# A change to a kernel

A Trainium2 kernel in raw Bass. Each change is traced through the code before it is run; then its result is given, and at the end why.

## The inputs

The reference program's inputs, by name, type and shape:

~~~text
L0_attn_x: float32 [8, 1024, 256]
L0_attn_w_attn: float32 [256, 768]
L0_attn_w_proj: float32 [256, 256]
L0_ffn_router_weight: float32 [64, 256]
L0_ffn_expert_bias: float32 [64]
L0_ffn_w1: float32 [64, 256, 128]
L0_ffn_w2: float32 [64, 128, 256]
L0_ffn_sw1: float32 [512, 256]
L0_ffn_sw2: float32 [256, 512]
L1_attn_W_qkv: float32 [256, 768]
L1_attn_b_qkv: float32 [768]
L1_attn_W_out: float32 [256, 256]
L1_attn_b_out: float32 [256]
L1_ffn_router_w: float32 [256, 8]
L1_ffn_router_bias: float32 []
L1_ffn_gate_w: float32 [8, 256, 128]
L1_ffn_up_w: float32 [8, 256, 128]
L1_ffn_down_w: float32 [8, 128, 256]
L1_ffn_s_gate_w: float32 [256, 512]
L1_ffn_s_up_w: float32 [256, 512]
L1_ffn_s_down_w: float32 [512, 256]
~~~

## The kernel

This version passes the check below. Parts that the changes do not touch are left out, as marked.

~~~python
import concourse.bass as bass
from concourse import mybir
from contextlib import ExitStack
fp32 = mybir.dt.float32
f32r = mybir.dt.float32r
bf16 = mybir.dt.bfloat16
i32 = mybir.dt.int32
ALU = mybir.AluOpType
ACT = mybir.ActivationFunctionType
AX = mybir.AxisListType
B, T, C = 8, 1024, 256
N = B * T
NH, HD = 16, 16
P = 128
KC = C // P
BLK = 512
TPB = BLK // P
# ... lines 18 to 26 left out
def take(eng, *pairs):
    for sem, n in pairs:
        eng.sem_inc(sem, -n)
# ... lines 30 to 32 left out
    def sb(self, name, shape, dt=fp32):
        return self.ctx.enter_context(self.nc.sbuf_tensor(f"{self.name}_{name}", shape, dt))
    def ps(self, name, shape, dt=fp32):
        return self.ctx.enter_context(self.nc.psum_tensor(f"{self.name}_{name}", shape, dt))
    def sem(self, name):
        self.sems.append(self.nc.alloc_semaphore(f"{self.name}_{name}"))
        return self.sems[-1]
# ... lines 40 to 58 left out
def phase_qkv(nc, x_d, w_d, qh_d, ql_d, kh_d, kl_d, v_d):
    with Phase(nc, "qkv") as ph:
# ... lines 61 to 69 left out
        rs = ph.sb("rs", [P, TPB])
        xn = ph.sb("xn", [P, TPB, C])
        xh = ph.sb("xh", [P, 2, KC, BLK], f32r)
        xl = ph.sb("xl", [P, 2, KC, BLK], f32r)
# ... lines 74 to 84 left out
        x_loaded = [ph.sem(f"x_loaded{j}") for j in range(2)]
# ... lines 86 to 88 left out
        xn_ready = ph.sem("xn_ready")
        xn_turned = ph.sem("xn_turned")
        xh_ready = ph.sem("xh_ready")
        xl_ready = ph.sem("xl_ready")
# ... lines 93 to 105 left out
        with nc.Block() as block:
            @block.sync
            def _(e):
                def load(b, j):
                    e.dma_start(x[:, j], x_v[b, j]).then_inc(x_loaded[j], 16)
# ... lines 111 to 132 left out
            def _(e):
# ... lines 134 to 140 left out
                with e.Fori(0, 2 * B):
                    e.wait_ge(var_ready, 1)
                    e.tensor_tensor(rs[:], ve[:], mhalf[:], ALU.pow).then_inc(rstd_ready, 1)
                    take(e, (var_ready, 1))
            @block.vector
            def _(e):
                step = Chain(e, dve_chain)
                e.wait_ge(w_loaded, 16)
                step(e.tensor_scalar(wf[:, :, 0:C], wf[:, :, 0:C], HD ** -0.5, None, ALU.mult))
# ... lines 150 to 152 left out
                def stages(a, b):
                    if a is not None:
                        j = a[1]
                        e.wait_ge(x_loaded[j], 16)
                        variance(e, step, x[:, j], st, mv, ve, var_ready)
                        e.wait_ge(rstd_ready, 1)
                        for t in range(TPB):
                            e.tensor_scalar(xn[:, t], x[:, j, t], mv[:, t, 0:1], rs[:, t:t + 1],
                                            ALU.subtract, ALU.mult).then_inc(xn_ready, 1)
                        take(e, (x_loaded[j], 16), (rstd_ready, 1))
# ... lines 163 to 169 left out
                    if a is not None:
# ... lines 171 to 173 left out
                        e.tensor_tensor(xl[:, a[1]], t_ps[:], xh[:, a[1]].bitcast(fp32), ALU.subtract
                                        ).then_inc(xl_ready, 1)
# ... lines 176 to 179 left out
            def _(e):
# ... lines 181 to 183 left out
                def stages(a, b):
# ... lines 185 to 190 left out
                    if a is not None:
                        e.wait_ge(xn_turned, 1)
                        e.activation(xh[:, a[1]], t_ps[:], ACT.Copy).then_inc(xh_ready, 1)
                        take(e, (xn_turned, 1))
# ... lines 195 to 203 left out
            def _(e):
# ... lines 205 to 207 left out
                def stages(a, b):
                    if b is not None:
                        j = b[1]
                        e.wait_ge(xl_ready, 1)
                        e.wait_ge(qk_read, 1)
                        for c in range(4):
                            cols = slice(c * P, (c + 1) * P)
                            product(e, qk[:, c], (lambda k: wh[:, k, cols], lambda k: wl[:, k, cols]),
                                    (lambda k: xh[:, j, k], lambda k: xl[:, j, k]), KC).then_inc(qk_ready, 1)
                        take(e, (xl_ready, 1), (qk_read, 1))
                    if a is not None:
                        for t in range(TPB):
                            e.wait_ge(xn_ready, t + 1)
                            for k in range(KC):
                                i = e.transpose(t_ps[:, k, t * P:(t + 1) * P], xn[:, t, k * P:(k + 1) * P], ident[:])
                        i.then_inc(xn_turned, 1)
                        take(e, (xn_ready, TPB))
                    if b is not None:
                        e.wait_ge(v_read, 1)
                        for t in range(TPB):
                            cols = slice(t * P, (t + 1) * P)
                            i = product(e, vp[:, t], (lambda k: xh[:, j, k, cols], lambda k: xl[:, j, k, cols]),
# ... lines 230 to 233 left out
def phase_softmax_attention(nc, qh_d, ql_d, kh_d, kl_d, v_d, o_d):
# ... lines 235 to 240 left out
    with Phase(nc, "att") as ph:
# ... lines 242 to 317 left out
        with nc.Block() as block:
# ... lines 319 to 389 left out
            def _(e):
# ... lines 391 to 399 left out
                with e.Fori(0, G):
                    for n in range(NPC):
# ... lines 402 to 407 left out
                        else:
                            e.reduce_max(mx[:, h, at, q:q + 1], m_ps[:, n % MBUF, 0:w], AX.X).then_inc(m_free, 1)
# ... lines 410 to 416 left out
            def _(e):
                def maxima():
                    e.wait_ge(maxt_ready, 1)
                    e.activation(nmt[:], e_ps[0:32, 0, 1, BLK - P:BLK], ACT.Copy, scale=-1.0).then_inc(nmt_ready, 1)
# ... lines 421 to 426 left out
                def group(first, more):
                    for s, (u, ps) in enumerate(steps):
# ... lines 429 to 440 left out
                        e.activation(out, src, ACT.Exp).then_inc(exp_done, 1)
# ... lines 442 to 458 left out
            def _(e):
# ... lines 460 to 478 left out
                def scores(j, s):
# ... lines 480 to 523 left out
                def group(j, first, more, more2):
                    i, u = FROM, -LAG
                    for s in range(NS):
# ... lines 527 to 533 left out
                        scores(j, s)
# ... lines 535 to 562 left out
        self.eng, self.sem, self.n = eng, sem, 0
# ... lines 564 to 581 left out
    step(e.affine_select(out=ident[:], in_=ident[:], compare_op=ALU.not_equal, fill=1.0, base=0,
                         pattern=[[-1, ident.shape[0]]], channel_multiplier=1))
# ... lines 584 to 601 left out
def scaling(e, mv, rs, nmr, rstd_ready, signal):
    e.wait_ge(rstd_ready, 1)
    e.scalar_tensor_tensor(nmr[:], mv[:, :, 0], -1.0, rs[:], ALU.mult, ALU.mult).then_inc(signal, 1)
    take(e, (rstd_ready, 1))
def phase_project_route(nc, layer, o_d, rden_d, x_d, wp_d, rw_d, rb_d, yb_d, xo_d, xh_d, xl_d, xg_d, rt_d):
    E, K, NB = (E0, K0, E0) if layer == 0 else (E1, K1, 1)
    with Phase(nc, f"prj{layer}") as ph:
# ... lines 609 to 611 left out
        rbias = ph.sb("rbias", [P, NB])
# ... lines 613 to 624 left out
        rs = ph.sb("rs", [P, 2, TPB])
        nmr = ph.sb("nmr", [P, 2, TPB])
        yn = ph.sb("yn", [P, TPB, C])
        xo = ph.sb("xo", [P, 2, TPB, C])
# ... lines 629 to 635 stand in the diff
        pick = ph.sb("pick", [P, TPB, 8])
        mask = ph.sb("mask", [P, TPB, E])
        ssum = ph.sb("ssum", [P, TPB])
        rt = ph.sb("rt", [E, 2, BLK])
        t_ps = ph.ps("t_ps", [P, KC, BLK])
        y_ps = ph.ps("y_ps", [P, TPB, C])
        l_ps = ph.ps("l_ps", [P, TPB, E])
        r_ps = ph.ps("r_ps", [E, BLK])
        if layer == 1:
            ybias = ph.sb("ybias", [P, C])
            y = ph.sb("y", [P, TPB, C])
            ls = ph.sb("ls", [P, TPB, E])
            lmax = ph.sb("lmax", [P, TPB])
            shifted = ph.sem("shifted")
# ... lines 650 to 656 left out
        x_loaded = [ph.sem(f"x_loaded{j}") for j in range(2)]
# ... lines 658 to 666 left out
        yvar_ready = ph.sem("yvar_ready")
        yrstd_ready = ph.sem("yrstd_ready")
        y_scale = ph.sem("y_scale")
        yn_ready = ph.sem("yn_ready")
# ... lines 671 to 673 left out
        x_scale = ph.sem("x_scale")
        xn_ready = ph.sem("xn_ready")
        xn_turned = ph.sem("xn_turned")
        xh_ready = ph.sem("xh_ready")
        xl_ready = ph.sem("xl_ready")
        xhl_relayed = ph.sem("xhl_relayed")
        logits = ph.sem("logits")
        scores = ph.sem("scores")
        choice_ready = ph.sem("choice_ready")
# ... lines 683 to 691 stand in the diff
        def turned(d):
            return d.rearrange("(b c p) (j t) -> b j p c t", b=B, p=P, j=2)
        o_heads = o_d.rearrange("(b k h r) (j t) -> b j k h r t", b=B, k=KC, r=32, j=2)
        rden_heads = rden_d.rearrange("(b k h r) (j t) -> b j k h r t", b=B, k=KC, r=1, j=2)
        den_rows = o_d.rearrange("(b h r) (s t) -> b r h s t", b=B, r=32, t=P)
        rden_rows = rden_d.rearrange("(b h) (s t) -> b h s t", b=B, t=P)
        r_rows = rt_d.rearrange("e (b j t) -> b j e t", b=B, j=2)
        with nc.Block() as block:
            @block.sync
            def _(e):
                def load_o(b, j):
                    for k in range(KC):
                        heads = o_heads[b, j, k]
                        e.dma_start(o[:, j, k], heads[:, 0:HD]).then_inc(o_loaded[j], 16)
                        e.dma_start(rden[:, j, k], rden_heads[b, j, k].broadcast_to((NH // KC, HD, BLK))
                                    ).then_inc(o_loaded[j], 16)
# ... lines 708 to 736 stand in the diff
                e.dma_start(wf[:, :, C:C + E], rw_d).then_inc(w_loaded, 16)
                e.dma_start(rbias[:], rb_d.rearrange("(o n) -> o n", o=1).broadcast_to((P, NB))).then_inc(w_loaded, 16)
                if layer == 1:
                    e.dma_start(ybias[:], yb_d.rearrange("(o n) -> o n", o=1).broadcast_to((P, C))
                                ).then_inc(w_loaded, 16)
                for j in range(2):
                    load_x(0, j)
# ... lines 744 to 754 left out
            def _(e):
# ... lines 756 to 760 left out
                def stages(a, b, c, d):
                    if c is not None:
                        e.wait_ge(xvar_ready, 1)
                        e.tensor_tensor(rs[:, 1], ve[:, 1], mhalf[:], ALU.pow).then_inc(xrstd_ready, 1)
                        take(e, (xvar_ready, 1))
                    if b is not None:
                        e.wait_ge(yvar_ready, 1)
# ... lines 768 to 776 stand in the diff
                step = Chain(e, dve_chain)
                e.wait_ge(den_loaded[0], 16)
                e.reciprocal(den[:, 0], den[:, 0]).then_inc(rden_ready[0], 1)
                e.wait_ge(den_loaded[1], 16 * (B - 1))
                e.reciprocal(den[:, 1:B], den[:, 1:B]).then_inc(rden_ready[1], 1)
                e.wait_ge(w_loaded, 48 if layer == 0 else 64)
                split_weights(e, step, wf, wh, wl)
                step(e.memset(sb[:, :, E:E + 8 - K], 3e38))
                step(e.memset(pick[:, :, K:8], 3e38))
                e.sem_inc(pe_consts, 1)
# ... lines 787 to 792 stand in the diff
                    e.wait_ge(y_ready, 1)
                    if layer == 1:
                        step(e.tensor_tensor(y[:], y_ps[:], ybias[:].unsqueeze(1).broadcast_to((P, TPB, C)), ALU.add))
                    variance(e, step, y, st[:, 0], mv[:, 0], ve[:, 0], yvar_ready)
                    take(e, (y_ready, 1))
                def divide(j):
                    e.wait_ge(o_loaded[j], 4 * 16)
                    e.tensor_tensor(att[:], o[:, j], rden[:, j], ALU.mult).then_inc(att_ready, 1)
                    take(e, (o_loaded[j], 4 * 16))
                def softmax_shift():
                    e.wait_ge(logits, 1)
                    step(e.reduce_max(lmax[:], l_ps[:], AX.X))
# ... lines 805 to 817 stand in the diff
                    step.settle()
                    step(e.tensor_copy(pick[:, :, 0:K], top[:, :, 0:K]))
                    for t in range(TPB):
                        e.match_replace(rep[:, t], pick[:, t], sb[:, t], -3e38)
                    step.settle()
                    choice = e.tensor_scalar(mask[:], rep[:, :, 0:E], -1e38, None, ALU.is_lt)
                    if layer == 0:
                        choice.then_inc(choice_ready, 1)
                        step.settle()
                    else:
# ... lines 828 to 839 stand in the diff
                        residual(c[1])
                    if b is not None:
                        projected()
                    if c is not None:
                        scaling(e, mv[:, 1], rs[:, 1], nmr[:, 1], xrstd_ready, x_scale)
                    if a is not None:
                        divide(a[1])
                    if layer == 1 and d is not None:
                        softmax_shift()
# ... lines 849 to 855 stand in the diff
                        take(e, (ah_ready, 1))
                    if c is not None:
                        e.wait_ge(xh_ready, 1)
                        e.tensor_tensor(xl[:, c[1]], t_ps[:], xh[:, c[1]].bitcast(fp32), ALU.subtract
                                        ).then_inc(xl_ready, 1)
                        take(e, (xh_ready, 1))
                    if d is not None:
                        weigh(d[1])
                    step.close()
                pipeline(e, stages, 4)
# ... lines 866 to 874 stand in the diff
                        e.wait_ge(x_scale, 1)
                        for t in range(TPB):
# ... lines 877 to 891 stand in the diff
                        e.activation(ah[:], att[:], ACT.Copy).then_inc(ah_ready, 1)
# ... lines 893 to 916 stand in the diff
            def _(e):
                e.wait_ge(pe_consts, 2)
                e.sem_inc(y_free, 1)
# ... lines 920 to 925 left out
                def stages(a, b, c, d):
                    if b is not None:
# ... lines 928 to 930 left out
                            cols = slice(t * P, (t + 1) * P)
                            i = product(e, y_ps[:, t], (lambda k: ah[:, k, cols], lambda k: al[:, k, cols]),
                                        (lambda k: wh[:, k, 0:C], lambda k: wl[:, k, 0:C]), KC)
# ... lines 934 to 946 stand in the diff
                    if d is not None:
                        e.wait_ge(choice_ready, 1)
                        for t in range(TPB):
                            i = e.transpose(r_ps[:, t * P:(t + 1) * P], mask[:, t], ident[:])
# ... lines 951 to 954 left out
def phase_shared_and_slots(nc, xh_d, xl_d, s1_d, s2_d, mt_d, acc0_d, acc1_d, xg_d, slots):
    HALF = N // 2
    ROUNDS = CAP // 8
    with Phase(nc, "shf") as ph:
# ... lines 959 to 965 left out
        xh = ph.sb("xh", [P, 2, KC, BLK], f32r)
        xl = ph.sb("xl", [P, 2, KC, BLK], f32r)
# ... lines 968 to 1005 left out
        def turned(d):
            return d.rearrange("(b c p) (j t) -> b j p c t", b=B, p=P, j=2)
# ... lines 1008 to 1010 left out
        with nc.Block() as block:
            @block.sync
            def _(e):
                def load(b, j):
                    e.dma_start(xh[:, j].bitcast(fp32), turned(xh_d)[b, j]).then_inc(loaded[j], 16)
                    e.dma_start(xl[:, j].bitcast(fp32), turned(xl_d)[b, j]).then_inc(loaded[j], 16)
# ... lines 1017 to 1067 left out
            def _(e):
# ... lines 1069 to 1075 left out
                step(e.tensor_tensor(key[:], key[:], early[:], ALU.mult))
# ... lines 1077 to 1081 left out
                step(e.tensor_scalar(first[:], val[0:E0], 0.0, float(HALF), ALU.is_gt, ALU.mult))
# ... lines 1083 to 1089 left out
                step(e.tensor_tensor(both[:, 0], both[:, 0], slot_no[:], ALU.mult))
                step(e.tensor_scalar(first[:], first[:], -1.0, float(N), ALU.mult, ALU.add))
# ... lines 1092 to 1131 left out
            def _(e):
                def hidden(j):
                    e.wait_ge(loaded[j], 32)
                    for f in range(NF):
                        e.wait_ge(h_free, f + 1)
                        cols = slice(f * P, (f + 1) * P)
                        product(e, h_ps[:, f], (lambda k: w1h[:, k, cols], lambda k: w1l[:, k, cols]),
                                (lambda k: xh[:, j, k], lambda k: xl[:, j, k]), KC).then_inc(h_ready, 1)
# ... lines 1140 to 1162 left out
def phase_experts(nc, slots, xg_d, w1_d, w2_d, acc0_d, acc1_d):
# ... lines 1164 to 1166 left out
    with Phase(nc, "exp") as ph:
# ... lines 1168 to 1193 left out
        with nc.Block() as block:
# ... lines 1195 to 1234 left out
            def _(e):
                def pair(n, s, turn):
# ... lines 1237 to 1240 left out
                    for j in range(2):
                        e.wait_ge(y_ready, j + 1)
                        e.tensor_scalar(y[:, 2 * s + j], y_ps[:, j, 0:C], xs[:, 2 * s + j, C + 2 * n + j:C + 2 * n + j + 1],
                                        None, ALU.mult).then_inc(out_ready, 1)
# ... lines 1245 to 1279 left out
def phase_linear_qkv(nc, x1_d, acc0_d, acc1_d, w_d, bqk_d, bv_d, x2_d, fq_d, fk_d, fkt_d, v_d):
    FE = 1e-4
    with Phase(nc, "lqk") as ph:
# ... lines 1283 to 1298 left out
        rs = ph.sb("rs", [P, 2, TPB])
        nmr = ph.sb("nmr", [P, 2, TPB])
        xn = ph.sb("xn", [P, TPB, C])
        xh = ph.sb("xh", [P, 2, KC, BLK], f32r)
        xl = ph.sb("xl", [P, 2, KC, BLK], f32r)
# ... lines 1304 to 1318 left out
        x_loaded = [ph.sem(f"x_loaded{j}") for j in range(2)]
        inputs_used = ph.sem("inputs_used")
        sum_ready = ph.sem("sum_ready")
        yvar_ready = ph.sem("yvar_ready")
        yrstd_ready = ph.sem("yrstd_ready")
        y_scale = ph.sem("y_scale")
        yn_ready = ph.sem("yn_ready")
        xvar_ready = ph.sem("xvar_ready")
        xrstd_ready = ph.sem("xrstd_ready")
        x_scale = ph.sem("x_scale")
        xn_ready = ph.sem("xn_ready")
        xn_turned = ph.sem("xn_turned")
        xh_ready = ph.sem("xh_ready")
        xl_ready = ph.sem("xl_ready")
# ... lines 1333 to 1342 left out
        def tiles(d):
            return d.rearrange("(b j t p) c -> b j p t c", j=2, t=TPB, p=P)
        def turned(d):
            return d.rearrange("(b c p) (j t) -> b j p c t", b=B, p=P, j=2)
        kt_v = fkt_d.rearrange("(b f j t p) c -> b j f p t c", b=B, f=2, j=2, t=TPB)
        v_v = v_d.rearrange("(b f j t p) c -> b j f p t c", b=B, f=2, j=2, t=TPB)
        with nc.Block() as block:
            @block.sync
            def _(e):
                def load(b, j):
                    e.dma_start(a0[:, j], tiles(acc0_d[0:N])[b, j]).then_inc(a_loaded[j], 16)
                    e.dma_start(a1[:, j], tiles(acc1_d[0:N])[b, j]).then_inc(a_loaded[j], 16)
                    e.dma_start(x1[:, j], tiles(x1_d)[b, j]).then_inc(x_loaded[j], 16)
                def stages(a, b, c):
                    if b is not None:
                        j = b[1]
                        e.wait_ge(inputs_used, 1)
                        e.dma_start(tiles(x2_d)[b[0], j], x2[:, j]).then_inc(x2_stored[j], 16)
# ... lines 1361 to 1363 left out
                    if c is not None:
# ... lines 1365 to 1370 left out
                        for d, k in ((fq_d, 0), (fk_d, 2)):
                            e.dma_start(turned(d)[c[0], j], phi[:, j, k:k + 2]).then_inc(stored[j], 16)
# ... lines 1373 to 1377 left out
                e.dma_start(bv[:], bv_d.rearrange("(o n) -> o n", o=1).broadcast_to((P, C))).then_inc(w_loaded, 16)
# ... lines 1379 to 1382 left out
            def _(e):
# ... lines 1384 to 1390 left out
                def stages(a, b, c):
# ... lines 1392 to 1396 left out
                    if b is not None:
                        e.wait_ge(xvar_ready, 1)
                        e.tensor_tensor(rs[:, 1], ve[:, 1], mhalf[:], ALU.pow).then_inc(xrstd_ready, 1)
                        take(e, (xvar_ready, 1))
                    if a is not None:
                        e.wait_ge(yvar_ready, 1)
                        e.tensor_tensor(rs[:, 0], ve[:, 0], mhalf[:], ALU.pow).then_inc(yrstd_ready, 1)
                        take(e, (yvar_ready, 1))
                pipeline(e, stages, 3)
            @block.vector
            def _(e):
                step = Chain(e, dve_chain)
                e.wait_ge(w_loaded, 48)
                step(e.tensor_scalar(wf[:, :, 0:C], wf[:, :, 0:C], HD ** -0.5, None, ALU.mult))
                step(e.tensor_scalar(bqk[:, 0:2], bqk[:, 0:2], HD ** -0.5, None, ALU.mult))
# ... lines 1412 to 1417 left out
                def stages(a, b, c):
                    if b is not None:
                        j = b[1]
                        e.wait_ge(x_loaded[j], 16)
                        e.wait_ge(yn_ready, 1)
# ... lines 1423 to 1425 left out
                        take(e, (x_loaded[j], 16), (yn_ready, 1))
                    if a is not None:
                        e.wait_ge(sum_ready, 1)
                        variance(e, step, a0[:, a[1]], st[:, 0], mv[:, 0], ve[:, 0], yvar_ready)
                        take(e, (sum_ready, 1))
                    if b is not None:
                        scaling(e, mv[:, 1], rs[:, 1], nmr[:, 1], xrstd_ready, x_scale)
                    if a is not None:
                        scaling(e, mv[:, 0], rs[:, 0], nmr[:, 0], yrstd_ready, y_scale)
                    if c is not None:
# ... lines 1436 to 1447 left out
                        e.tensor_tensor(vo[:, j, :, :, 0:HD], vp[:].rearrange("p t (h d) -> p t h d", d=HD),
                                        bv[:].rearrange("p (h d) -> p h d", d=HD).unsqueeze(1)
                                        .broadcast_to((P, TPB, NH, HD)), ALU.add).then_inc(vo_ready, 1)
                        take(e, (exp_ready, 4), (v_ready, 1))
                    if b is not None:
                        e.wait_ge(xh_ready, 1)
                        e.tensor_tensor(xl[:, b[1]], t_ps[:], xh[:, b[1]].bitcast(fp32), ALU.subtract
                                        ).then_inc(xl_ready, 1)
# ... lines 1456 to 1459 left out
            def _(e):
# ... lines 1461 to 1464 left out
                def exponential(k):
                    e.wait_ge(qk_ready, k + 1)
                    e.activation(ex[:, k], qk[:, k], ACT.Exp, bias=bqk[:, k:k + 1]).then_inc(exp_ready, 1)
                def stages(a, b, c):
# ... lines 1469 to 1473 left out
                    if b is not None:
                        e.wait_ge(x_scale, 1)
                        for t in range(TPB):
                            e.activation(xn[:, t], x2[:, b[1], t], ACT.Identity, bias=nmr[:, 1, t:t + 1],
                                         scale=rs[:, 1, t:t + 1]).then_inc(xn_ready, 1)
                        take(e, (x_scale, 1))
# ... lines 1480 to 1482 left out
                    if a is not None:
                        j = a[1]
                        e.wait_ge(x2_stored[j], 16)
                        e.wait_ge(y_scale, 1)
                        for t in range(TPB):
                            i = e.activation(yn[:, t], a0[:, j, t], ACT.Identity, bias=nmr[:, 0, t:t + 1],
                                             scale=rs[:, 0, t:t + 1])
                        i.then_inc(yn_ready, 1)
                        take(e, (x2_stored[j], 16), (y_scale, 1))
                    if b is not None:
                        e.wait_ge(xn_turned, 1)
                        e.activation(xh[:, b[1]], t_ps[:], ACT.Copy).then_inc(xh_ready, 1)
                        take(e, (xn_turned, 1))
# ... lines 1496 to 1505 left out
            def _(e):
                e.wait_ge(pe_consts, 2)
                def stages(a, b, c):
                    if c is not None:
                        j = c[1]
                        e.wait_ge(xl_ready, 1)
                        for k in range(4):
                            cols = slice(k * P, (k + 1) * P)
                            product(e, qk[:, k], (lambda k: wh[:, k, cols], lambda k: wl[:, k, cols]),
                                    (lambda k: xh[:, j, k], lambda k: xl[:, j, k]), KC).then_inc(qk_ready, 1)
                        take(e, (xl_ready, 1))
                    if b is not None:
                        for t in range(TPB):
                            e.wait_ge(xn_ready, t + 1)
                            for k in range(KC):
                                i = e.transpose(t_ps[:, k, t * P:(t + 1) * P], xn[:, t, k * P:(k + 1) * P], ident[:])
                        i.then_inc(xn_turned, 1)
                        take(e, (xn_ready, TPB))
                    if c is not None:
                        for t in range(TPB):
                            cols = slice(t * P, (t + 1) * P)
                            i = product(e, vp[:, t], (lambda k: xh[:, j, k, cols], lambda k: xl[:, j, k, cols]),
                                        (lambda k: wh[:, k, 2 * C:3 * C], lambda k: wl[:, k, 2 * C:3 * C]), KC)
                        i.then_inc(v_ready, 1)
                    if c is not None:
                        if b is not None:
                            e.wait_ge(xl_ready, 1)
# ... lines 1533 to 1540 left out
def phase_linear_attention(nc, fq_d, fk_d, fkt_d, v_d, o_d):
    G, F, R, S = 2 * B, 8, 4, 2
    NBUF = 4
    RT, ST = P // R, P // S
    with Phase(nc, "lin") as ph:
# ... lines 1546 to 1581 left out
        with nc.Block() as block:
# ... lines 1583 to 1627 left out
            def _(e):
                e.wait_ge(sides_ready, 1)
                e.reduce_sum(side[:], own[:].rearrange("p (r n) -> p n r", n=2), AX.X).then_inc(sides_ready, 1)
# ... lines 1631 to 1638 left out
                def group(par, more):
                    for c in range(KB):
                        if c + 1 < KB or more:
                            low_masks(c + 1)
                        if c < KB - 1:
                            e.wait_ge(s_ready, c + 1)
                            e.tensor_tensor(state[:, par, :, 0:VW], s_ps[:], own[:].unsqueeze(2)
                                            .broadcast_to((P, F, VW)), ALU.mult).then_inc(state_ready, 1)
# ... lines 1647 to 1762 left out
def phase_project_ffn(nc, o_d, rden_d, x_d, wp_d, rw_d, rb_d, yb_d, x3_d, wt_d, weights, out_d):
    E, K = E1, K1
# ... lines 1765 to 1767 left out
    with Phase(nc, "fin") as ph:
# ... lines 1769 to 1778 left out
        rbias = ph.sb("rbias", [P, 1])
# ... lines 1780 to 1789 left out
        xo = ph.sb("xo", [P, TPB, C])
        x3 = ph.sb("x3", [P, TPB, C])
        xh = ph.sb("xh", [P, 2, KC, BLK], f32r)
        xl = ph.sb("xl", [P, 2, KC, BLK], f32r)
# ... lines 1794 to 1800 left out
        rs = ph.sb("rs", [P, 3, TPB])
        nmr = ph.sb("nmr", [P, 3, TPB])
        den = ph.sb("den", [P, B, P])
        ls = ph.sb("ls", [P, TPB, E])
        lmax = ph.sb("lmax", [P, TPB])
        sc = ph.sb("sc", [P, TPB, E])
        sb = ph.sb("sb", [P, TPB, E + 8 - K])
# ... lines 1808 to 1810 left out
        mask = ph.sb("mask", [P, TPB, E])
        ssum = ph.sb("ssum", [P, TPB])
        rt = ph.sb("rt", [E, BLK])
# ... lines 1814 to 1818 left out
        l_ps = w_ps[:, 0, 0:2 * TPB * E].rearrange("p (t e) -> p t e", e=2 * E)
# ... lines 1820 to 1837 left out
        yvar_ready = ph.sem("yvar_ready")
        yrstd_ready = ph.sem("yrstd_ready")
        y_scale = ph.sem("y_scale")
        yn_ready = ph.sem("yn_ready")
        x_loaded = ph.sem("x_loaded")
        xo_ready = ph.sem("xo_ready")
        xo_stored = ph.sem("xo_stored")
# ... lines 1845 to 1847 left out
        x_scale = ph.sem("x_scale")
        xn_ready = ph.sem("xn_ready")
        xn_turned = ph.sem("xn_turned")
        xh_ready = ph.sem("xh_ready")
        xl_ready = ph.sem("xl_ready")
        logits = ph.sem("logits")
        shifted = ph.sem("shifted")
        scores = ph.sem("scores")
        choice_ready = ph.sem("choice_ready")
        choice_turned = ph.sem("choice_turned")
        rt_ready = ph.sem("rt_ready")
# ... lines 1859 to 1878 left out
        def tiles(d):
            return d.rearrange("(b j t p) c -> b j p t c", j=2, t=TPB, p=P)
# ... lines 1881 to 1895 left out
        with nc.Block() as block:
            @block.sync
            def _(e):
# ... lines 1899 to 1904 left out
                def load_x(b, j):
                    e.dma_start(x[:], tiles(x_d)[b, j]).then_inc(x_loaded, 16)
# ... lines 1907 to 1910 left out
                def residual(b, j, load):
# ... lines 1912 to 1914 left out
                    e.dma_start(tiles(x3_d)[b, j], xo[:]).then_inc(xo_stored, 16)
                    take(e, (xo_ready, 1))
                def residual_kept():
                    e.wait_ge(xo_stored, 16)
                    e.sem_inc(xo_free, 1)
                    take(e, (xo_stored, 16))
                def route(b, j):
                    e.wait_ge(rt_ready, 1)
                    e.sem_inc(rt_relayed, 1)
                    e.dma_start(wt_rows[b, j], rt[:]).then_inc(rt_stored, 16)
# ... lines 1925 to 1930 left out
                def result(b, j):
                    e.wait_ge(out_ready, 1)
                    e.dma_start(tiles(out_d)[b, j], yf).then_inc(out_stored, 16)
# ... lines 1934 to 2005 left out
            def _(e):
# ... lines 2007 to 2044 left out
                def choose():
                    e.wait_ge(scores, 1)
                    step(e.reduce_sum(ssum[:], sc[:], AX.X))
                    step(e.reciprocal(ssum[:], ssum[:]))
                    step(e.tensor_tensor(sc[:], sc[:], ssum[:].unsqueeze(2).broadcast_to((P, TPB, E)), ALU.mult))
                    step(e.tensor_tensor(sb[:, :, 0:E], sc[:], rbias[:].unsqueeze(1).broadcast_to((P, TPB, E)),
                                         ALU.add))
                    for t in range(TPB):
                        e.max(top[:, t], sb[:, t, 0:E])
                    step.settle()
                    step(e.tensor_copy(pick[:, :, 0:K], top[:, :, 0:K]))
                    for t in range(TPB):
                        e.match_replace(rep[:, t], pick[:, t], sb[:, t], -3e38)
                    step.settle()
                    step(e.tensor_scalar(mask[:], rep[:, :, 0:E], -1e38, None, ALU.is_lt))
                    step(e.tensor_tensor(sc[:], sc[:], mask[:], ALU.mult))
                    step(e.reduce_sum(ssum[:], sc[:], AX.X))
                    step(e.tensor_scalar(ssum[:], ssum[:], 1e-20, None, ALU.add))
                    step(e.reciprocal(ssum[:], ssum[:]))
                    e.tensor_tensor(mask[:], sc[:], ssum[:].unsqueeze(2).broadcast_to((P, TPB, E)), ALU.mult
                                    ).then_inc(choice_ready, 1)
                    take(e, (scores, 1))
# ... lines 2067 to 2164 left out
            def _(e):
# ... lines 2166 to 2170 left out
                def normalise_y():
                    e.wait_ge(y_scale, 1)
                    for t in range(TPB):
                        i = e.activation(row[:, t], row[:, t], ACT.Identity, bias=nmr[:, 0, t:t + 1],
                                         scale=rs[:, 0, t:t + 1])
                    i.then_inc(yn_ready, 1)
                    take(e, (y_scale, 1))
                def normalise_x():
                    e.wait_ge(x_scale, 1)
                    for t in range(TPB):
                        e.activation(row[:, t], xo[:, t], ACT.Identity, bias=nmr[:, 1, t:t + 1],
                                     scale=rs[:, 1, t:t + 1]).then_inc(xn_ready, 1)
# ... lines 2183 to 2204 left out
                def normalise_result():
                    e.wait_ge(f_scale, 1)
                    for t in range(TPB):
                        i = e.activation(yf[:, t], yf[:, t], ACT.Identity, bias=nmr[:, 2, t:t + 1],
                                         scale=rs[:, 2, t:t + 1])
# ... lines 2210 to 2340 left out
def build(nc, x, w_attn, w_proj, router0, bias0, w1, w2, sw1, sw2, w_qkv, bqk, bv, w_out, b_out, router1, bias1,
# ... lines 2342 to 2362 left out
    weights = dram("weights", E1, N)
# ... lines 2364 to 2414 left out
~~~

## The check

Each version is built for the chip and then run in the instruction-level simulator with its race detector on. The run must end, and the outputs must be finite and agree with the reference within bounds. A version can fail by a data race, a semaphore race, a deadlock, NaN or inf, wrong values, a read of memory that it has not written, or a refusal by the build. The simulator fills memory that was never written with NaN and refuses most reads of bytes that still belong to an earlier tile.

## Change 1, to the kernel above

~~~diff
--- before.py
+++ after.py
@@ -629,7 +629,7 @@
         xn = ph.sb("xn", [P, 2, TPB, XW])
         xh = ph.sb("xh", [P, 2, KC, BLK], f32r)
         xl = ph.sb("xl", [P, 2, KC, BLK], f32r)
-        sc = ph.sb("sc", [P, TPB, E])
+        sc = ph.sb("sc", [P, 2, TPB, E])
         sb = ph.sb("sb", [P, TPB, E + 8 - K])
         rep = ph.sb("rep", [P, TPB, E + 8 - K])
         top = ph.sb("top", [P, TPB, 8])
@@ -683,9 +683,11 @@
         choice_turned = ph.sem("choice_turned")
         rt_ready = ph.sem("rt_ready")
         weights_ready = ph.sem("weights_ready")
+        xo_seen = ph.sem("xo_seen")
+        xo_stored = [ph.sem(f"xo_stored{j}") for j in range(2)]
         x_stored = [ph.sem(f"x_stored{j}") for j in range(2)]
         r_stored = [ph.sem(f"r_stored{j}") for j in range(2)]
-        X_STORES = 16 * 3
+        X_STORES = 16 * 2
         R_STORES = 16 * (2 if layer == 0 else 1)
         def tiles(d):
             return d.rearrange("(b j t p) c -> b j p t c", j=2, t=TPB, p=P)
@@ -708,29 +710,32 @@
                 def load_x(b, j):
                     e.dma_start(x[:, j], tiles(x_d)[b, j]).then_inc(x_loaded[j], 16)
                 def stages(a, b, c, d):
+                    if c is not None:
+                        j = c[1]
+                        e.wait_ge(xo_seen, 1)
+                        if a is not None:
+                            load_x(a[0], a[1])
+                        e.dma_start(tiles(xo_d)[c[0], j], xo[:, j]).then_inc(xo_stored[j], 16)
+                        take(e, (xo_seen, 1))
+                    if d is not None:
+                        j = d[1]
+                        e.wait_ge(xhl_relayed, 1)
+                        e.dma_start(turned(xh_d)[d[0], j], xh[:, j].bitcast(fp32)).then_inc(x_stored[j], 16)
+                        e.dma_start(turned(xl_d)[d[0], j], xl[:, j].bitcast(fp32)).then_inc(x_stored[j], 16)
+                        take(e, (xhl_relayed, 1))
                     if a is not None:
                         e.wait_ge(o_free, 1)
                         if not final(a):
                             load_o(a[0] + 1, a[1])
                         take(e, (o_free, 1))
                     if d is not None:
+                        e.wait_ge(rt_ready, 1)
+                        e.dma_start(r_rows[d[0], d[1]], rt[:, d[1]]).then_inc(r_stored[d[1]], 16)
+                        take(e, (rt_ready, 1))
                         if layer == 0:
                             e.wait_ge(weights_ready, 1)
                             e.dma_start(tiles(xg_d[0:N])[d[0], d[1]], xn[:, d[1]]).then_inc(r_stored[d[1]], 16)
                             take(e, (weights_ready, 1))
-                        e.wait_ge(rt_ready, 1)
-                        e.dma_start(r_rows[d[0], d[1]], rt[:, d[1]]).then_inc(r_stored[d[1]], 16)
-                        take(e, (rt_ready, 1))
-                    if c is not None:
-                        j = c[1]
-                        e.wait_ge(xl_ready, 1)
-                        e.sem_inc(xhl_relayed, 1)
-                        e.dma_start(turned(xh_d)[c[0], j], xh[:, j].bitcast(fp32)).then_inc(x_stored[j], 16)
-                        e.dma_start(turned(xl_d)[c[0], j], xl[:, j].bitcast(fp32)).then_inc(x_stored[j], 16)
-                        e.dma_start(tiles(xo_d)[c[0], j], xo[:, j]).then_inc(x_stored[j], 16)
-                        if a is not None:
-                            load_x(a[0], a[1])
-                        take(e, (xl_ready, 1))
                 for b in range(B):
                     e.dma_start(den[:, b], den_rows[b, HD]).then_inc(den_loaded[min(b, 1)], 16)
                 e.dma_start(wf[:, :, 0:C], wp_d).then_inc(w_loaded, 16)
@@ -768,9 +773,10 @@
                         e.tensor_tensor(rs[:, 0], ve[:, 0], mhalf[:], ALU.pow).then_inc(yrstd_ready, 1)
                         j = b[1]
                         e.wait_ge(x_loaded[j], 16)
+                        e.wait_ge(xo_stored[j], 16)
                         e.wait_ge(yn_ready, 1)
                         e.tensor_tensor(xo[:, j], x[:, j], yn[:], ALU.add).then_inc(xo_ready, 1)
-                        take(e, (yvar_ready, 1), (x_loaded[j], 16), (yn_ready, 1))
+                        take(e, (yvar_ready, 1), (x_loaded[j], 16), (xo_stored[j], 16), (yn_ready, 1))
                 pipeline(e, stages, 4)
             @block.vector
             def _(e):
@@ -787,6 +793,7 @@
                 step.close()
                 def residual(j):
                     e.wait_ge(xo_ready, 1)
+                    e.sem_inc(xo_seen, 1)
                     variance(e, step, xo[:, j], st[:, 1], mv[:, 1], ve[:, 1], xvar_ready)
                     take(e, (xo_ready, 1))
                 def projected():
@@ -805,13 +812,13 @@
                     e.tensor_tensor(ls[:], l_ps[:], lmax[:].unsqueeze(2).broadcast_to((P, TPB, E)), ALU.subtract
                                     ).then_inc(shifted, 1)
                     take(e, (logits, 1))
-                def choose():
+                def choose(j):
                     e.wait_ge(scores, 1)
                     if layer == 1:
-                        step(e.reduce_sum(ssum[:], sc[:], AX.X))
+                        step(e.reduce_sum(ssum[:], sc[:, j], AX.X))
                         step(e.reciprocal(ssum[:], ssum[:]))
-                        step(e.tensor_tensor(sc[:], sc[:], ssum[:].unsqueeze(2).broadcast_to((P, TPB, E)), ALU.mult))
-                    step(e.tensor_tensor(sb[:, :, 0:E], sc[:], rbias[:].unsqueeze(1).broadcast_to((P, TPB, E)),
+                        step(e.tensor_tensor(sc[:, j], sc[:, j], ssum[:].unsqueeze(2).broadcast_to((P, TPB, E)), ALU.mult))
+                    step(e.tensor_tensor(sb[:, :, 0:E], sc[:, j], rbias[:].unsqueeze(1).broadcast_to((P, TPB, E)),
                                          ALU.add))
                     for t in range(TPB):
                         e.max(top[:, t], sb[:, t, 0:E])
@@ -828,12 +835,12 @@
                         step(choice)
                     take(e, (scores, 1))
                 def weigh(j):
-                    step(e.tensor_tensor(sc[:], sc[:], mask[:], ALU.mult))
-                    step(e.reduce_sum(ssum[:], sc[:], AX.X))
+                    step(e.tensor_tensor(sc[:, j], sc[:, j], mask[:], ALU.mult))
+                    step(e.reduce_sum(ssum[:], sc[:, j], AX.X))
                     step(e.tensor_scalar(ssum[:], ssum[:], 1e-20, None, ALU.add))
                     step(e.reciprocal(ssum[:], ssum[:]))
                     weights = xn[:, j, :, C:XW] if layer == 0 else mask[:]
-                    e.tensor_tensor(weights, sc[:], ssum[:].unsqueeze(2).broadcast_to((P, TPB, E)), ALU.mult
+                    e.tensor_tensor(weights, sc[:, j], ssum[:].unsqueeze(2).broadcast_to((P, TPB, E)), ALU.mult
                                     ).then_inc(weights_ready if layer == 0 else choice_ready, 1)
                 def stages(a, b, c, d):
                     if c is not None:
@@ -849,7 +856,7 @@
                     if b is not None:
                         scaling(e, mv[:, 0], rs[:, 0], nmr[:, 0], yrstd_ready, y_scale)
                     if d is not None:
-                        choose()
+                        choose(d[1])
                     if a is not None:
                         e.wait_ge(ah_ready, 1)
                         e.tensor_tensor(al[:], att[:], ah[:].bitcast(fp32), ALU.subtract).then_inc(al_ready, 1)
@@ -866,9 +873,19 @@
             @block.scalar
             def _(e):
                 for j in range(2):
+                    e.sem_inc(xo_stored[j], 16)
                     e.sem_inc(x_stored[j], X_STORES)
                     e.sem_inc(r_stored[j], R_STORES)
                 def stages(a, b, c, d):
+                    if d is not None:
+                        if layer == 0:
+                            e.wait_ge(logits, 1)
+                            e.activation(sc[:, d[1]], l_ps[:], ACT.Sigmoid).then_inc(scores, 1)
+                            take(e, (logits, 1))
+                        else:
+                            e.wait_ge(shifted, 1)
+                            e.activation(sc[:, d[1]], ls[:], ACT.Exp).then_inc(scores, 1)
+                            take(e, (shifted, 1))
                     if c is not None:
                         j = c[1]
                         e.wait_ge(r_stored[j], R_STORES)
@@ -877,15 +894,6 @@
                             e.activation(xn[:, j, t, 0:C], xo[:, j, t], ACT.Identity, bias=nmr[:, 1, t:t + 1],
                                          scale=rs[:, 1, t:t + 1]).then_inc(xn_ready, 1)
                         take(e, (r_stored[j], R_STORES), (x_scale, 1))
-                    if d is not None:
-                        if layer == 0:
-                            e.wait_ge(logits, 1)
-                            e.activation(sc[:], l_ps[:], ACT.Sigmoid).then_inc(scores, 1)
-                            take(e, (logits, 1))
-                        else:
-                            e.wait_ge(shifted, 1)
-                            e.activation(sc[:], ls[:], ACT.Exp).then_inc(scores, 1)
-                            take(e, (shifted, 1))
                     if a is not None:
                         e.wait_ge(att_ready, 1)
                         e.sem_inc(o_free, 1)
@@ -893,24 +901,25 @@
                         take(e, (att_ready, 1))
                     if b is not None:
                         j = b[1]
-                        e.wait_ge(x_stored[j], X_STORES)
                         e.wait_ge(y_scale, 1)
                         for t in range(TPB):
                             i = e.activation(yn[:, t], y[:, t], ACT.Identity, bias=nmr[:, 0, t:t + 1],
                                              scale=rs[:, 0, t:t + 1])
                         i.then_inc(yn_ready, 1)
                         e.drain().then_inc(y_free, 1)
-                        take(e, (x_stored[j], X_STORES), (y_scale, 1))
+                        take(e, (y_scale, 1))
                     if c is not None:
+                        e.wait_ge(x_stored[c[1]], X_STORES)
                         e.wait_ge(xn_turned, 1)
                         e.activation(xh[:, c[1]], t_ps[:], ACT.Copy).then_inc(xh_ready, 1)
-                        take(e, (xn_turned, 1))
+                        take(e, (x_stored[c[1]], X_STORES), (xn_turned, 1))
                     if d is not None:
                         e.wait_ge(choice_turned, 1)
                         e.activation(rt[:, d[1]], r_ps[:], ACT.Copy).then_inc(rt_ready, 1)
                         take(e, (choice_turned, 1))
                 pipeline(e, stages, 4)
                 for j in range(2):
+                    e.wait_ge(xo_stored[j], 16)
                     e.wait_ge(x_stored[j], X_STORES)
                     e.wait_ge(r_stored[j], R_STORES)
             @block.tensor
@@ -934,13 +943,14 @@
                         i.then_inc(y_ready, 1)
                         take(e, (al_ready, 1), (y_free, 1))
                     if d is not None:
-                        e.wait_ge(xhl_relayed, 1)
+                        e.wait_ge(xl_ready, 1)
+                        e.sem_inc(xhl_relayed, 1)
                         for t in range(TPB):
                             cols = slice(t * P, (t + 1) * P)
                             i = product(e, l_ps[:, t], (lambda k: xh[:, d[1], k, cols], lambda k: xl[:, d[1], k, cols]),
                                         (lambda k: wh[:, k, C:C + E], lambda k: wl[:, k, C:C + E]), KC)
                         i.then_inc(logits, 1)
-                        take(e, (xhl_relayed, 1))
+                        take(e, (xl_ready, 1))
                     if c is not None:
                         turn(xn[:, c[1]], xn_ready).then_inc(xn_turned, 1)
                         take(e, (xn_ready, TPB))
~~~

### Trace

**Step 1. Hunks in order.**
- `sc` becomes `[P, 2, TPB, E]`.
- New semaphores are `xo_seen` and `xo_stored[0..1]`. `X_STORES` goes from 48 to 32.
- Sync: a tick now runs xo_seen, load x, store xo, xhl_relayed, store xh/xl, o_free, rt, then weights (layer 0).
- GpSimd: adds a wait on `xo_stored[j]` before writing `xo[:, j]`, and a take of it after.
- Vector: `residual` raises `xo_seen`; `choose(j)` and `weigh(j)` index `sc[:, j]`.
- Scalar: seeds `xo_stored` with 16, runs Sigmoid/Exp before the c block, moves the `x_stored` wait from b to the xh copy, and adds a final wait.
- Tensor: waits on `xl_ready` directly and raises `xhl_relayed` itself.

**Step 2. Tick arithmetic.** Sixteen items pass through four stages. At tick t, a is item t, b is t-1, c is t-2 and d is t-3. a and c share a parity; b and d have the other one. Ticks run 0 to 18.

**Step 3. x buffer.** Items 0 and 1 load before the pipeline. At tick 2 sync waits `xo_seen`, then loads item 2 into `x[:, 0]`. Item 0 was read by gpsimd at tick 1 in `xo[:, j] = x[:, j] + yn`, whose completion raises `xo_ready`; vector waits on it and only then runs `e.sem_inc(xo_seen, 1)`. The read is therefore over before the load. At tick 15 item 15 loads; from tick 16 `a` is None and no load follows. Every item is loaded exactly once.

**Step 4. xo buffer.** At tick 3 gpsimd writes item 2 into `xo[:, 0]`. Its readers for item 0 were the DMA of tick 2, vector's variance and scalar's xn activations. `e.wait_ge(xo_stored[j], 16)` covers the DMA. The others are covered by `yn_ready`: scalar raises it at tick 3 after waiting `x_scale` and `xn_turned` at tick 2, which need the variance and all four `xn_ready`.

**Step 5. yn lost a wait; is it still safe?** Scalar's b block no longer waits `x_stored`. At tick 2 it rewrites `yn`, which gpsimd read at tick 1. The chain is xo_ready, vector's variance, xvar_ready, xrstd_ready, x_scale, and scalar's c block waits `x_scale` before b. At tick 16 c is item 14, so the chain also exists at the last b.

**Step 6. xh and xl.** At tick 4 scalar writes item 2 into `xh[:, 0]`. The DMA of item 0 was issued at sync tick 3, and `wait_ge(x_stored[c[1]], X_STORES)` asks for both stores, 2 × 16 = 32. Tensor read item 0 for logits at tick 3, before the turn whose `xn_turned` scalar also waits on. Vector's `xl` write follows `xh_ready`, so it inherits both. The stores themselves start after `xhl_relayed`, raised behind `wait_ge(xl_ready, 1)`; `xl_ready` comes after xh and xl are complete.

**Step 7. t_ps.** Tensor's turn at tick 3 overwrites banks that scalar and vector read at tick 2. Tensor waited `xl_ready` from tick 2 in its d block just before. Scalar's read preceded `xh_ready`, vector's preceded `xl_ready`. No bank is shared in time.

**Step 8. sc with Sigmoid first.** At tick 4 scalar writes `sc[:, 1]` with no prior `x_scale` wait in that tick. With a single buffer, vector's `weigh` of tick 3 could still be reading. Now `weigh(0)` of tick 3 holds `sc[:, 0]`. At tick 5 `sc[:, 0]` is rewritten; vector ran tick 4's x_scale after `weigh(0)`, and scalar waited on that at tick 4. All printed uses of `sc` in the phase carry `j` or `d[1]`, and `sc[:, j]` keeps the shape `[P, TPB, E]`.

**Step 9. l_ps, ls, mask, r_ps.** Tensor writes `l_ps` at t+1 after `xl_ready` of t, which vector raises after `choose` waited `scores`; so the read of `l_ps` is done. The same `scores` wait frees `ls`. Vector's next `mask` write follows new scores, hence new logits, hence tensor work after the transposes. `r_ps` is rewritten after `choice_ready`, which needs Sigmoid/Exp that follows the rt copy on scalar; the Trainium skill gives ScalarE's queue as strict FIFO.

**Step 10. Rows and weights.** Swapping the rt and xg stores leaves two increments of `r_stored` in layer 0, so 32 still fits. Scalar's c wait guards `xn[:, j]` and, one tick later, `rt[:, j]`.

**Step 11. Semaphore seeds and ends.** Gpsimd's first `xo_stored[0]` wait at tick 1 can meet only scalar's seed, because the first store needs xo from after that wait. For the final scalar wait on `xo_stored[1]`, gpsimd's last take is at tick 16 and precedes its tick 17 `xrstd_ready`, which reaches scalar through `x_scale`. The remaining 16 can only be item 15's store. `x_stored` is alike: item 13's count is taken at tick 17, and item 15's stores are issued at tick 18.

**Step 12. Can xo_seen run ahead?** Vector's second increment (tick 3) is not ordered after sync's first wait (tick 2): gpsimd made item 1's xo from the initial load. The third needs `x_loaded[0]` of item 2, issued after sync's wait. So the lead is at most one. Both increments come from vector in order, so the wait for 1 always stands for the first, and the take precedes sync's next wait. `xhl_relayed` has the same form, from tensor alone. Scalar's `xn_ready`, raised four times against waits of `t + 1`, is likewise one producer running ahead.

**Step 13. Takes beside increments.** Gpsimd's take of `x_loaded[j]` may fall after the next load's increments begin. The matching wait has already passed and the next follows the take in program order, so no stale count is accepted.

**Step 14. Deadlock.** Scalar at tick t first waits logits or shifted. Those need `xl_ready` of t-1, plus, for layer 1, vector's residual, projected, first scaling and divide. `divide` needs o loads issued at sync tick t-2; projected needs `al_ready` and `y_free` of t-1. None needs scalar's tick t. Gpsimd needs item t-1's x and item t-3's store, both at the head of sync tick t-1. Scalar's `r_stored` and `x_stored` need sync tick t-1, whose waits end with `rt_ready` or `weights_ready` of t-1. No cycle closes.

**Step 15. Space and build.** `sc` grows by 16·E bytes per partition; the total cannot be formed. Three semaphores are added; how many are live is in lines left out. No operand changes its memory or dtype.

**Step 16. Weighing.** No fault was found. The riskiest access is scalar's early write of `sc`, closed by the second buffer and the previous tick's `wait_ge(x_scale, 1)`. The remaining doubt lies in how the detector treats `xo_seen` leading by one. The forecast is a pass.

Verdict before the run: it passes the check (chance of passing: 84 in 100).

### Result

The version passed the check. It also gave the right result on a Trainium2 chip.

## Why change 1 passed

A near version failed with a data race:

~~~text
RaceCondition: Single-core race (core 0)
WRITE(prj0_sc) without proper synchronization with prior op READ(prj0_sc) which is DVE instruction #2972, but this WRITE is only synchronized with DVE instructions through #2967.
Prior Instruction I-4142 : DVE TensorTensor wait:S[prj0_dve_chain]>=13 out=[dt.float32@prj0_xn_set+256:[[2560, 128], [320, 4], [1, 64]]] in=[dt.float32@prj0_sc_set:[[256, 128], [1, 256]], dt.float32@prj0_ssum_set:[[4, 128], [1, 4], [0, 64]]] op=AluOpType.mult  update:S[prj0_weights_ready]++1
[cut]
~~~

From that version to this one (the hunks that bear on the fault; 2 others are left out):

~~~diff
--- before.py
+++ after.py
@@ -630,5 +630,5 @@
         xh = ph.sb("xh", [P, 2, KC, BLK], f32r)
         xl = ph.sb("xl", [P, 2, KC, BLK], f32r)
-        sc = ph.sb("sc", [P, TPB, E])
+        sc = ph.sb("sc", [P, 2, TPB, E])
         sb = ph.sb("sb", [P, TPB, E + 8 - K])
         rep = ph.sb("rep", [P, TPB, E + 8 - K])
@@ -836,10 +836,10 @@
                     take(e, (scores, 1))
                 def weigh(j):
-                    step(e.tensor_tensor(sc[:], sc[:], mask[:], ALU.mult))
-                    step(e.reduce_sum(ssum[:], sc[:], AX.X))
+                    step(e.tensor_tensor(sc[:, j], sc[:, j], mask[:], ALU.mult))
+                    step(e.reduce_sum(ssum[:], sc[:, j], AX.X))
                     step(e.tensor_scalar(ssum[:], ssum[:], 1e-20, None, ALU.add))
                     step(e.reciprocal(ssum[:], ssum[:]))
                     weights = xn[:, j, :, C:XW] if layer == 0 else mask[:]
-                    e.tensor_tensor(weights, sc[:], ssum[:].unsqueeze(2).broadcast_to((P, TPB, E)), ALU.mult
+                    e.tensor_tensor(weights, sc[:, j], ssum[:].unsqueeze(2).broadcast_to((P, TPB, E)), ALU.mult
                                     ).then_inc(weights_ready if layer == 0 else choice_ready, 1)
                 def stages(a, b, c, d):
@@ -881,9 +881,9 @@
                         if layer == 0:
                             e.wait_ge(logits, 1)
-                            e.activation(sc[:], l_ps[:], ACT.Sigmoid).then_inc(scores, 1)
+                            e.activation(sc[:, d[1]], l_ps[:], ACT.Sigmoid).then_inc(scores, 1)
                             take(e, (logits, 1))
                         else:
                             e.wait_ge(shifted, 1)
-                            e.activation(sc[:], ls[:], ACT.Exp).then_inc(scores, 1)
+                            e.activation(sc[:, d[1]], ls[:], ACT.Exp).then_inc(scores, 1)
                             take(e, (shifted, 1))
                     if c is not None:
~~~

The place most easily broken is scalar's Sigmoid of layer 0, which now stands ahead of the c block. It waits only for `logits`. The logits follow tensor's `e.wait_ge(xl_ready, 1)`, and vector raises `xl_ready` before it runs `weigh`, so the last tick's `weigh` may still be reading `sc`. The Exp of layer 1 is not exposed in this way: it waits for `shifted`, which vector raises after the last tick's `weigh`.

The line that keeps this right is `sc = ph.sb("sc", [P, 2, TPB, E])`, indexed by `d[1]`. The next write goes to the other half. The same half returns two ticks later, after scalar's intervening `e.wait_ge(x_scale, 1)`, which vector raises after the older `weigh`.

The near version had one `sc`. Its message names a write of `prj0_sc` against the read in the TensorTensor that raises `prj0_weights_ready`, the last operation of `weigh`. The read is #2972 and the order reached #2967. `weigh` has five instructions, so #2967 is likely the `xl` subtract. The writer is not named; likely it is the Sigmoid.

Before change 1 the single buffer was protected by the c block's `x_scale` wait ahead of the Sigmoid, and by sync raising `xhl_relayed` only after `weights_ready` and `rt_ready`. The deciding rule, that a write must be synchronized with another engine's last read, comes from the message.

The trace in hindsight. The forecast was right. Step 8 decided it: it named the single-buffer overlap with `weigh` that the near run reports, and closed it with the second half and the previous tick's `x_scale`. This also holds at tick 18, where c is None: item 13's `weigh` ran at tick 16 and `x_scale` was raised at tick 17.

The overlap in step 8 exists only in layer 0, because `shifted` orders the Exp of layer 1 after the last `weigh`. Recounted: 16 items over ticks 0 to 18, `X_STORES` 32, three new semaphores, growth 16·E bytes.

The result settles the doubt over `xo_seen` leading by one, and the space and semaphore count left open in step 15. The tick arithmetic of step 2 and everything built on it assume the `pipeline` helper, whose lines are left out.

To carry over. When a wait or a whole block moves earlier on one engine of a software pipeline, check each buffer it writes against the last reader of the previous tick, and confirm that the awaited semaphore is raised after that read. If it is not, check that a second buffer and a wait in the intervening tick cover the reuse.
